# A change to a kernel

A Trainium2 kernel in raw Bass. Each change is traced through the code before it is run; then its result is given, and at the end why.

## The inputs

From the reference program:

~~~python
kernel_name = 'mk_macaron_d2_jaxref_r8_f95d7f'
~~~

The reference program's inputs, by name, type and shape:

~~~text
L0_attn_x: float32 [32, 256, 128]
L0_attn_Wq: float32 [128, 128]
L0_attn_bq: float32 [128]
L0_attn_Wd: float32 [128, 32]
L0_attn_bd: float32 [32]
L0_attn_Wu: float32 [32, 256]
L0_attn_bu: float32 [256]
L0_attn_Wo: float32 [128, 128]
L0_attn_bo: float32 [128]
L0_ffn_weight: float32 [128, 128]
L0_ffn_aux_weight1: float32 [128, 128]
L0_ffn_aux_weight2: float32 [128, 128]
L0_ffn_bias: float32 [128]
L1_attn_Q: float32 [64, 128, 16]
L1_attn_K: float32 [64, 128, 16]
L1_attn_V: float32 [64, 128, 16]
L1_attn_W: float32 [128, 64, 16]
L1_ffn_w_freq_real: float32 [128, 128]
L1_ffn_w_freq_imag: float32 [128, 128]
L1_ffn_bias: float32 [128]
~~~

## The kernel

This version passes the check below. Parts that the changes do not touch are left out, as marked.

~~~python
import concourse.bass as bass
import numpy as np
from concourse import mybir
from contextlib import ExitStack
F32 = mybir.dt.float32
F32R = mybir.dt.float32r
BF16 = mybir.dt.bfloat16
ALU = mybir.AluOpType
ACT = mybir.ActivationFunctionType
AX = mybir.AxisListType
B, T, D = 32, 256, 128
P = 128
TILES = B * T // P
BT = T // P
G = 16
GT = TILES // G
GB = B // G
GW = GT * D
H0, R = 16, 32
E0 = D // H0
H, DQ, DV = 16, 64, 64
PAIRS = H // 2
EPS = 1e-5
Z_EPS = 1e-6
MASKED = -3.0e38
SCORE_SCALE = 1.0 / D
OUT_SCALE = 1.0 / H
LEAD = 5
class Count:
    def __init__(self, i, step=1, base=0):
        self.i, self.step, self.base = i, step, base
    def __add__(self, n):
        return Count(self.i, self.step, self.base + n)
    __radd__ = __add__
    def __sub__(self, n):
        return self + -n
    def __mul__(self, n):
        return Count(self.i, self.step * n, self.base * n)
    __rmul__ = __mul__
def count(n):
    return n.i * n.step + n.base if isinstance(n, Count) else n
def phases(eng, plan, early={}):
    def turn(stages, t):
        for lead, f in stages:
            if 0 <= t + lead < G:
                f(t + lead, (t + lead) % 2)
    last = (G - LEAD) // 2
    before = []
# ... lines 49 to 63 left out
        before = stages
# ... lines 65 to 68 left out
def batches(eng, batch):
    batch(0, 0, first=True)
    batch(1, 1)
    with eng.bass.Fori(1, B // 2 - 1, engines=[eng.engine], head_slot={eng.engine: 0}) as i:
        for j in range(2):
            batch(Count(i, 2, j), j)
    batch(B - 2, 0)
    batch(B - 1, 1, last=True)
def has_batch(b):
    return isinstance(b, Count) or b < B
def above_0(n):
    return isinstance(n, Count) or n > 0
def build(nc, x, Wq, bq, Wd, bd, Wu, bu, Wo, bo, W1, W2, W3, ffn_bias, Q, K, V, W, w_re, w_im, fft_bias, dft, out):
    ctx = ExitStack()
    with ctx:
        def sb(name, shape, dt=F32):
            return ctx.enter_context(nc.sbuf_tensor(name, shape, dt))
        def sem(name):
            return ctx.enter_context(nc.semaphore(name))
# ... lines 88 to 97 left out
        FFN_B, FFT_B, KV_B = (0, 0, 1), (0, 1, 1), (1, 1, 2)
# ... lines 99 to 109 left out
        wz = sb("wz", [P, PAIRS, D])
        half_neg = sb("half_neg", [P, GT]); eps_t = sb("eps_t", [P, GT])
        bst = sb("bst", [P, 2, GT, 6]); mv = sb("mv", [P, 2, GT, 2])
        veps = sb("veps", [P, 2, GT]); rstd = sb("rstd", [P, 2, GT]); minus_1 = sb("minus_1", [P, GT])
        neg_mean = sb("neg_mean", [P, 2, GT]); shift = sb("shift", [P, 2, GT])
        act_pause = sb("act_pause", [P, 2])
        pause = sb("pause", [P, 7])
        z_bst = sb("z_bst", [P, BT, 6]); z_mv = sb("z_mv", [P, BT, 2]); z_veps = sb("z_veps", [P, BT])
        z_rstd = sb("z_rstd", [P, BT]); z_xn = sb("z_xn", [P, BT * D]); z_xT = sb("z_xT", [P, T])
        xn = sb("xn", [P, 2, GW])
        xT = sb("xT", [P, 2, GW])
        th = sb("th", [P, 2, GW])
        xl_hi = sb("xl_hi", [P, 2, GW], F32R); xl_lo = sb("xl_lo", [P, 2, GW], F32R)
        eq = sb("eq", [P, GW]); rq = sb("rq", [P, GW]); ek = sb("ek", [P, GT, P])
        phq = sb("phq", [P, 2, GW]); phk = sb("phk", [P, GT, P])
        vones = sb("vones", [P, GT, P + 1])
        cbd = sb("cbd", [P, GB, P + H0])
        den = sb("den", [P, GT, H0]); zr = sb("zr", [P, GT, H0])
        y0 = sb("y0", [P, GT, P]); yT0 = sb("yT0", [P, GW])
        x_hi = sb("x_hi", [P, 2, T], F32R); x_lo = sb("x_lo", [P, 2, T], F32R)
        qk_raw = sb("qk_raw", [P, 2 * T]); qk_odd = sb("qk_odd", [P, 2, P])
        qk_hi = sb("qk_hi", [P, 2, P + T], F32R); qk_lo = sb("qk_lo", [P, 2, P + T], F32R)
        neg_max = sb("neg_max", [P, 2, 4]); rsum = sb("rsum", [P, 2, 4]); rinv = sb("rinv", [P, 2, 4])
        pr = sb("pr", [P, 3, 2, 3, P])
        pT = sb("pT", [P, 2, 2, 3, P])
        vv = space[:, 0:2 * BT * H * DV].rearrange("p (r t n) -> p r t n", r=2, t=BT)
        y_ring = space[:, 2 * BT * H * DV:]
        yT = y_ring.rearrange("p (r a t) -> p r a t", r=2, a=PAIRS)
        ps = ctx.enter_context(nc.psum_tensor("ps", [P, 8, 512], F32))
        in_x = [sem(f"in_x{k}") for k in range(5)]; in_ffn = sem("in_ffn")
        in_small = sem("in_small"); in_bias = sem("in_bias"); in_ffn_bias = sem("in_ffn_bias"); in_wo = sem("in_wo"); in_rows = sem("in_rows"); in_qk = sem("in_qk"); in_v = sem("in_v"); in_w = sem("in_w")
        pool_const = sem("pool_const"); row_step = sem("row_step")
        su_pe = sem("su_pe"); su_ev = sem("su_ev"); su_row = sem("su_row"); bias_ready = sem("bias_ready")
        su_hi = sem("su_hi"); su_lo = sem("su_lo")
        stats_done = sem("stats_done"); mv_ready = sem("mv_ready")
        pool_step = sem("pool_step"); rstd_ready = sem("rstd_ready")
        shift_ready = sem("shift_ready"); neg_mean_ready = sem("neg_mean_ready")
        xn_ready = sem("xn_ready"); xn_act_ready = sem("xn_act_ready"); tr_done = sem("tr_done"); xT_ready = sem("xT_ready"); xllo_ready = sem("xllo_ready"); wlin_ready = sem("wlin_ready")
        mm_done = sem("mm_done"); th_ready = sem("th_ready"); x_ready = sem("x_ready")
        q_done = sem("q_done"); kv_done = sem("kv_done"); ek_ready = sem("ek_ready"); eq_ready = sem("eq_ready"); v0_ready = sem("v0_ready"); phk_ready = sem("phk_ready"); phq_ready = sem("phq_ready")
        ctx_done = sem("ctx_done"); cbd_ready = sem("cbd_ready"); nd_done = sem("nd_done")
        den_ready = sem("den_ready"); zr_ready = sem("zr_ready"); y0_ready = sem("y0_ready"); y0t_done = sem("y0t_done"); yT0_ready = sem("yT0_ready")
        qk_done = sem("qk_done"); qk_out = sem("qk_out"); qkhi_ready = sem("qkhi_ready"); qklo_ready = sem("qklo_ready")
        s_done = sem("s_done"); max_ready = sem("max_ready"); exp_ready = sem("exp_ready")
        rinv_ready = sem("rinv_ready"); pn_ready = sem("pn_ready"); pt_done = sem("pt_done")
        pTa_ready = sem("pTa_ready"); pTb_ready = sem("pTb_ready")
        pv_done = sem("pv_done"); y_ready = sem("y_ready")
        v_done = sem("v_done"); v_ready = sem("v_ready"); w_done = sem("w_done")
        xhi_ready = sem("xhi_ready"); xlo_ready = sem("xlo_ready")
        z_stats_done = sem("z_stats_done"); z_mv_ready = sem("z_mv_ready"); z_veps_ready = sem("z_veps_ready")
        z_rstd_ready = sem("z_rstd_ready"); z_xn_ready = sem("z_xn_ready"); z_tr_done = sem("z_tr_done")
        z_xT_ready = sem("z_xT_ready"); out_ready = sem("out_ready"); half_fft_ready = sem("half_fft_ready"); bo_added = sem("bo_added"); fft_added = sem("fft_added"); out_done = sem("out_done")
        block = ctx.enter_context(nc.Block())
        FFN_LOADS, SMALL_LOADS, BIAS_LOADS = 3, 8, 3
        X_LOADS = (0, 1, 2, 4, 6, G)
        def xg(g, t=0, n=GT):
            return x_all[:, bass.ds(count(g * GW + t * D), n * D)]
        def xb(b, t=0, n=BT):
            return x_all[:, bass.ds(count(b * (BT * D) + t * D), n * D)]
        LIN_Q, LIN_KV, LIN_C, LIN_N, LIN_O = 1, 2, 4, 5, 7
        kv = ps[:, LIN_KV:LIN_KV + 2, :].rearrange("p b (t n) -> p (b t) n", n=2 * P)
        num_den = ps[:, LIN_N:LIN_N + 2, :].rearrange("p b (t n) -> p (b t) n", n=2 * P)
        BANK_OUT = 5
        def y_turned(g):
            return LIN_O if isinstance(g, int) and g == G - 1 else 0
        BANK_QK, BANK_S, BANK_X, BANK_T, BANK_Y = 0, 1, 5, 6, 7
        FIRST_X_BANK, FIRST_V_BANKS = BANK_Y, (BANK_X, BANK_T)
        FFN1, LIN, FFN2, SPEC1 = range(4)
        SOFT = 4 * G
        ACT_TILES = {FFN1: 2, LIN: 3, FFN2: 2, SPEC1: 2}
        X_TURN, LN_TURN, W_TURN, V_TURN, Z_TURN = 2, 4, 3, 6, 6
        def pr_of(p):
            return 0 if p % 2 == 0 else 1 + p % PAIRS // 2 % 2
        W_STEPS = ((0, 6), (6, 12), (12, 16))
        QK_SCALES = (SCORE_SCALE, 1.0)
        @block.sync
        def _(sp):
            def tiles_of(a, b0, b1):
                return a[b0:b1].rearrange("b (t p) d -> p (b t) d", p=P)
            for k, (loaded, g0, g1) in enumerate(zip(in_x, X_LOADS, X_LOADS[1:])):
                sp.dma_start(x_all[:, g0 * GW:g1 * GW].rearrange("p (t d) -> p t d", d=D), tiles_of(x, g0 * GB, g1 * GB)).then_inc(loaded, 16)
                if k == 0:
                    for w, src in ((1, W2), (2, W3), (0, W1)):
                        sp.dma_start(w123_s[:, w, :], src).then_inc(in_ffn, 16)
                if k == 3:
                    for dst, src in ((bd_s[:], bd), (wdT_s[:], Wd), (wu_s[:], Wu), (wre_s[:], w_re), (wim_s[:], w_im),
                                     (dft_s[:].rearrange("p a d -> p (a d)"), dft), (wq_s[:], Wq)):
                        sp.dma_start(dst, src).then_inc(in_small, 16)
            sp.dma_start(wo_s[:], Wo).then_inc(in_wo, 16)
            sp.dma_start(bo_rows[:], bo.partition_broadcast(P)).then_inc(in_rows, 16)
            sp.dma_start(fft_rows[:], fft_bias.partition_broadcast(P)).then_inc(in_rows, 16)
            sp.dma_start(qk_weights[:, 0:H * DQ], Q).then_inc(in_qk, 16)
            sp.dma_start(qk_weights[:, H * DQ:], K).then_inc(in_qk, 16)
            sp.dma_start(v_weights, V).then_inc(in_v, 16)
            sp.dma_start(out_weights, W).then_inc(in_w, 16)
            with sp.Fori(0, G) as i:
                g = Count(i)
                sp.wait_ge(out_ready, count(GB * g + GB))
                sp.dma_start(out[bass.ds(count(g * GB), GB)].rearrange("b (t p) d -> p (b t) d", p=P),
                             xg(g).rearrange("p (t d) -> p t d", d=D)).then_inc(out_done, 16)
            sp.wait_ge(out_done, 16 * G)
        @block.gpsimd
        def _(pool):
            nc.gpsimd.memset(ident[:], 0.0).then_inc(pool_step, 1)
            nc.gpsimd.memset(mask[:], 0.0).then_inc(pool_step, 1)
            nc.gpsimd.memset(head_mask[:], 1.0).then_inc(pool_step, 1)
            nc.gpsimd.memset(half_neg[:], -0.5)
            nc.gpsimd.memset(eps_t[:], EPS)
            nc.gpsimd.memset(minus_1[:], -1.0)
            nc.gpsimd.memset(vones[:], 1.0)
            pool.wait_ge(pool_step, 3)
            nc.gpsimd.affine_select(out=ident[:], in_=ident[:], compare_op=ALU.not_equal, fill=1.0, base=0,
                                    pattern=[[-1, P]], channel_multiplier=1).then_inc(pool_const, 1)
            pool.wait_ge(pool_const, 1)
            nc.gpsimd.tensor_tensor(row_col[:], ident[:, 0:2], ident[:, 32:34], ALU.add).then_inc(row_step, 1)
            pool.wait_ge(row_step, 1)
            nc.gpsimd.tensor_tensor(row_col[:], row_col[:], ident[:, 64:66], ALU.add).then_inc(row_step, 1)
            pool.wait_ge(row_step, 2)
            nc.gpsimd.tensor_copy(row_of[:], row_col[:].unsqueeze(2).to_broadcast([P, 2, P])).then_inc(pool_const, 1)
            nc.gpsimd.affine_select(out=mask[:], in_=mask[:], compare_op=ALU.is_ge, fill=MASKED, base=P,
                                    pattern=[[-1, T]], channel_multiplier=1).then_inc(pool_const, 1)
            hm = head_mask[:].rearrange("p a (h e) -> p (a h) e", e=E0)
            nc.gpsimd.affine_select(out=hm, in_=hm, compare_op=ALU.is_ge, fill=0.0, base=0,
                                    pattern=[[0, GB], [-E0, H0], [0, E0]], channel_multiplier=1).then_inc(pool_step, 1)
            pool.wait_ge(pool_step, 4)
            nc.gpsimd.affine_select(out=hm, in_=hm, compare_op=ALU.is_ge, fill=0.0, base=E0 - 1,
                                    pattern=[[0, GB], [E0, H0], [0, E0]], channel_multiplier=-1).then_inc(pool_const, 1)
            POOL0 = 4
            def inv_std(n, j, w):
                pool.wait_ge(mv_ready, count(n + 1))
                if above_0(n - 1):
                    pool.wait_ge(xn_ready, count(n - 1))
                if w == GT and above_0(n - 1):
                    pool.wait_ge(xn_act_ready, count(n - 1))
                if w == GT:
                    nc.gpsimd.tensor_tensor(neg_mean[:, j, :], mv[:, j, :, 0], minus_1[:], ALU.mult).then_inc(neg_mean_ready, 1)
                nc.gpsimd.tensor_tensor(veps[:, j, 0:w], mv[:, j, 0:w, 1], eps_t[:, 0:w], ALU.add).then_inc(pool_step, 1)
                pool.wait_ge(pool_step, count(n + (POOL0 + 1)))
                nc.gpsimd.tensor_tensor(rstd[:, j, 0:w], veps[:, j, 0:w], half_neg[:, 0:w], ALU.pow).then_inc(rstd_ready, 1)
                if w == GT:
                    pool.wait_ge(rstd_ready, count(n + 1))
                    pool.wait_ge(neg_mean_ready, count(n + 1))
                    nc.gpsimd.tensor_tensor(shift[:, j, :], neg_mean[:, j, :], rstd[:, j, :], ALU.mult).then_inc(shift_ready, 1)
            def g_inv_std(phase):
                return lambda g, j: inv_std(g + phase * G, j, GT)
            def add_bo(g, j):
                if isinstance(g, int) and g == 0:
                    pool.wait_ge(in_rows, 32)
                    nc.gpsimd.tensor_tensor(half_fft[:], fft_rows[:], half_neg[:, 0:1].to_broadcast([P, D]), ALU.mult).then_inc(half_fft_ready, 1)
                pool.wait_ge(xn_ready, count(g + (G + 1)))
                pool.wait_ge(xn_act_ready, count(g + (G + 1)))
                x_of = xg(g).rearrange("p (t d) -> p t d", d=D)
                nc.gpsimd.tensor_tensor(x_of, x_of, bo_rows[:].unsqueeze(1).to_broadcast([P, GT, D]), ALU.add).then_inc(bo_added, 1)
            phases(pool, [[(5, g_inv_std(phase))] + [(3, add_bo)] * (phase == LIN) for phase in (FFN1, LIN, FFN2, SPEC1)])
            pool.wait_ge(half_fft_ready, 1)
            def add_fft_bias(b):
                pool.wait_ge(z_xn_ready, count(BT * b + BT))
                x_of = xb(b).rearrange("p (t d) -> p t d", d=D)
                nc.gpsimd.tensor_tensor(x_of, x_of, half_fft[:].unsqueeze(1).to_broadcast([P, BT, D]), ALU.subtract).then_inc(fft_added, 1)
            def scale_probs(n, j, buf):
                pool.wait_ge(rinv_ready, count(n + 1))
                r = rinv[:, j, :].rearrange("p (h q) -> p h q", h=2)
                nc.gpsimd.tensor_tensor(pr[:, buf, :, 0, :], pr[:, buf, :, 0, :],
                                        r[:, :, 0:1].to_broadcast([P, 2, P]), ALU.mult)
                nc.gpsimd.tensor_tensor(pr[:, buf, :, 1:3, :].rearrange("p h b k -> p h (b k)"),
                                        pr[:, buf, :, 1:3, :].rearrange("p h b k -> p h (b k)"),
                                        r[:, :, 1:2].to_broadcast([P, 2, 2 * P]), ALU.mult).then_inc(pn_ready, 1)
            def z_inv_std(b):
                pool.wait_ge(z_mv_ready, count(b + 1))
                if above_0(b):
                    pool.wait_ge(z_xn_ready, count(BT * b))
                nc.gpsimd.tensor_tensor(z_veps[:], z_mv[:, :, 1], eps_t[:, 0:BT], ALU.add).then_inc(z_veps_ready, 1)
                pool.wait_ge(z_veps_ready, count(b + 1))
                nc.gpsimd.tensor_tensor(z_rstd[:], z_veps[:], half_neg[:, 0:BT], ALU.pow).then_inc(z_rstd_ready, 1)
            inv_std(SOFT, 0, BT)
            inv_std(SOFT + 1, 1, BT)
            def batch(b, jb, first=False, last=False):
                for p in range(PAIRS):
                    scale_probs(b * PAIRS + p, p % 2, pr_of(p))
                    if p == LN_TURN and has_batch(b + 2):
                        inv_std(b + (SOFT + 2), jb, BT)
                    if p == Z_TURN and not first:
                        z_inv_std(b - 1)
                    if p == 1 and above_0(b - 1):
                        add_fft_bias(b - 2)
            batches(pool, batch)
            add_fft_bias(B - 2)
            z_inv_std(B - 1)
            add_fft_bias(B - 1)
        @block.vector
        def _(dve):
            steps = [0]
            def rowstep(ins):
                steps[0] += 1
                ins.then_inc(su_row, 1)
                dve.wait_ge(su_row, count(steps[0]))
            rowstep(nc.vector.memset(bias_bf[:], 0.0))
            def split(cur, n, at, w):
                for part in range(3):
                    piece = bias_bf[32 * part:32 * part + n, at:at + w]
                    rowstep(nc.vector.tensor_copy(piece, cur))
                    if part < 2:
                        nxt = rest[0:n, part, 0:w]
                        rowstep(nc.vector.tensor_copy(nxt, piece))
                        rowstep(nc.vector.tensor_tensor(nxt, cur, nxt, ALU.subtract))
                        cur = nxt
            def ffn_bias_parts():
                dve.wait_ge(in_ffn_bias, 16)
                split(ffn_row[:], 1, 0, D)
                nc.vector.memset(rest[:, 0, 0:1], 0.0).then_inc(bias_ready, 1)
            def other_biases():
                dve.wait_ge(su_ev, 4)
                nc.vector.tensor_tensor(wkv_lo[:], ps[:, 4, 0:2 * D], wkv_hi[:].bitcast(F32), ALU.subtract)
                nc.vector.tensor_tensor(wq_lo[:], wq_s[:], wq_hi[:].bitcast(F32), ALU.subtract).then_inc(wlin_ready, 1)
                dve.wait_ge(in_bias, 16 * BIAS_LOADS)
                dve.wait_ge(pool_const, 1)
                rowstep(nc.vector.tensor_scalar(row_scale[:], ident[0:2, 0:1], -0.5, 1.0, ALU.mult, ALU.add))
                rowstep(nc.vector.tensor_scalar(rows[:, 0:D], rows[:, 0:D], row_scale[:], ident[0:2, 1:2], ALU.mult, ALU.add))
                rowstep(nc.vector.tensor_tensor(rows[:], ps[0:2, 7, 0:2 * D], rows[:], ALU.add))
                split(rows[:], 2, D, 2 * D)
                nc.vector.memset(rest[:, 0, 0:1], 0.0).then_inc(bias_ready, 1)
            ffn_bias_parts()
            def stats(n, xs, w, j, x_at):
                if above_0(x_at):
                    dve.wait_ge(x_ready, count(x_at))
                for t in range(w):
                    last = nc.vector.bn_stats(bst[:, j, t, :], xs(t))
                last.then_inc(stats_done, 1)
                dve.wait_ge(stats_done, count(n + 1))
                nc.vector.memset(pause[:, 4:5], 0.0)
                for t in range(w):
                    last = nc.vector.bn_aggr(mv[:, j, t, :], bst[:, j, t, :])
                last.then_inc(mv_ready, 1)
            def normalise(n, xs, w, j):
                dve.wait_ge(rstd_ready, count(n + 1))
                if above_0(n - 1):
                    dve.wait_ge(tr_done, count(n - 1))
                for t in range(w):
                    last = nc.vector.tensor_scalar(xn[:, j, t * D:(t + 1) * D], xs(t), mv[:, j, t, 0:1],
                                                   rstd[:, j, t:t + 1], ALU.subtract, ALU.mult)
                last.then_inc(xn_ready, 1)
            def g_stats(phase):
                def f(g, j):
                    if phase == FFN1 and isinstance(g, int) and g in X_LOADS:
                        dve.wait_ge(in_x[X_LOADS.index(g)], 16)
                    stats(g + phase * G, lambda t: xg(g, t, 1), GT, j, 0 if phase == FFN1 else g + ((phase - 1) * G + 1))
                return f
            def g_norm(phase):
                return lambda g, j: normalise(g + phase * G, lambda t: xg(g, t, 1), GT - ACT_TILES[phase], j)
            def add_tanh(k):
                def f(g, j):
                    dve.wait_ge(th_ready, count(g + (k * G + 1)))
                    nc.vector.scalar_tensor_tensor(out=xg(g), in0=th[:, j, :], scalar=0.5, in1=xg(g),
                                                   op0=ALU.mult, op1=ALU.add).then_inc(x_ready, 1)
                return f
            def add_bank(done, base, bank):
                def f(g, j):
                    if base == G:
                        dve.wait_ge(bo_added, count(g + 1))
                    dve.wait_ge(done, count(g + (base + 1)))
                    nc.vector.tensor_tensor(xg(g), ps[:, bank(j), :], xg(g), ALU.add).then_inc(x_ready, 1)
                return f
            def phi_k(g, j):
                dve.wait_ge(v0_ready, count(g + 1))
                if above_0(g):
                    dve.wait_ge(ctx_done, count(g))
                nc.vector.scalar_tensor_tensor(out=phk[:], in0=ek[:], scalar=1.0, in1=kv[:, :, 0:P],
                                               op0=ALU.min, op1=ALU.max).then_inc(phk_ready, 1)
            def phi_q(g, j):
                dve.wait_ge(eq_ready, count(g + 1))
                if above_0(g - 1):
                    dve.wait_ge(nd_done, count(g - 1))
                nc.vector.scalar_tensor_tensor(out=phq[:, j, :], in0=eq[:], scalar=1.0, in1=rq[:],
                                               op0=ALU.min, op1=ALU.add).then_inc(phq_ready, 1)
            def x_lin_low(g, j):
                dve.wait_ge(xT_ready, count(g + (G + 1)))
                if isinstance(g, Count) or g >= 2:
                    dve.wait_ge(q_done, count(g - 1))
                    dve.wait_ge(kv_done, count(g - 1))
                nc.vector.tensor_tensor(xl_lo[:, j, :], ps[:, 0, :], xl_hi[:, j, :].bitcast(F32), ALU.subtract).then_inc(xllo_ready, 1)
            def context_mask(g, j):
                dve.wait_ge(ctx_done, count(g + 1))
                if above_0(g):
                    dve.wait_ge(nd_done, count(g))
                c = ps[:, LIN_C, :].rearrange("p (b n) -> p b n", b=GB)
                nc.vector.tensor_tensor(cbd[:, :, 0:P], c[:, :, 0:P], head_mask[:], ALU.mult)
                nc.vector.tensor_tensor(cbd[:, :, P:], head_mask[:].rearrange("p b (h e) -> p b h e", e=E0)[:, :, :, 0],
                                        c[:, :, P:P + 1].to_broadcast([P, GB, H0]), ALU.mult).then_inc(cbd_ready, 1)
            def z_and_y(g, j):
                dve.wait_ge(nd_done, count(g + 1))
                nc.vector.tensor_scalar(den[:], num_den[:, :, P:P + H0], Z_EPS, None, ALU.add).then_inc(den_ready, 1)
                dve.wait_ge(den_ready, count(g + 1))
                nc.vector.reciprocal(zr[:], den[:]).then_inc(zr_ready, 1)
                dve.wait_ge(zr_ready, count(g + 1))
                if above_0(g):
                    dve.wait_ge(y0t_done, count(g))
                nc.vector.tensor_tensor(y0[:].rearrange("p t (h e) -> p t h e", e=E0),
                                        num_den[:, :, 0:P].rearrange("p t (h e) -> p t h e", e=E0),
                                        zr[:].unsqueeze(3).to_broadcast([P, GT, H0, E0]), ALU.mult).then_inc(y0_ready, 1)
            def ln_soft_stats(b, j):
                stats(b + SOFT, lambda t: xb(b, t, 1), BT, j, 4 * G if above_0(b - 1) else 3 * G + 1)
            def ln_soft_norm(b, j):
                normalise(b + SOFT, lambda t: xb(b, t, 1), BT, j)
            def x_low(b, j, bank=BANK_X):
                dve.wait_ge(xhi_ready, count(b + 1))
                nc.vector.tensor_tensor(x_lo[:, j, :], ps[:, bank, 0:T], x_hi[:, j, :].bitcast(F32), ALU.subtract).then_inc(xlo_ready, 1)
            def z_xT_out(b, w_after=None):
                dve.wait_ge(z_tr_done, count(b + 1))
                if above_0(b):
                    dve.wait_ge(w_done, count(b + 1 if w_after is None else w_after))
                nc.vector.tensor_copy(z_xT[:], ps[:, BANK_X, T:2 * T]).then_inc(z_xT_ready, 1)
            def qk_low(n, j):
                dve.wait_ge(qkhi_ready, count(n + 1))
                if above_0(2 * n - 2):
                    dve.wait_ge(s_done, count(2 * n - 2))
                nc.vector.tensor_tensor(qk_lo[:, j], qk_raw[:, P:] if j == 0 else ps[:, BANK_QK, P:],
                                        qk_hi[:, j].bitcast(F32), ALU.subtract).then_inc(qklo_ready, 1)
            def mask_scores(n, j):
# ... lines 428 to 438 left out
            def inv_sum(n, j):
                dve.wait_ge(exp_ready, count(2 * n + 2))
                if above_0(n - 1):
                    dve.wait_ge(pn_ready, count(n - 1))
                nc.vector.reciprocal(rinv[:, j, :], rsum[:, j, :]).then_inc(rinv_ready, 1)
            def probs_T(n, j):
                dve.wait_ge(pt_done, count(n + 1))
                if above_0(n - 1):
                    dve.wait_ge(pv_done, count(n - 1))
                nc.vector.tensor_copy(pT[:, j].rearrange("p h b q -> p (h b q)")[:, 0:512],
                                      ps[:, BANK_T, :]).then_inc(pTa_ready, 1)
            def values_copy(b, j, c):
                dve.wait_ge(v_done, count(4 * b + (c + 1)))
                if c == 0:
                    if above_0(PAIRS * (b - 1)):
                        dve.wait_ge(pv_done, count(PAIRS * (b - 1)))
                nc.vector.tensor_copy(vv[:, j, c % 2, 512 * (c // 2):512 * (c // 2) + 512], ps[:, BANK_X, :]).then_inc(v_ready, 1)
            def add_z(b, w_after=None):
                dve.wait_ge(w_done, count(b + 1 if w_after is None else w_after))
                nc.vector.tensor_tensor(xb(b), ps[:, BANK_X, 0:BT * D], xb(b), ALU.add).then_inc(x_ready, 1)
            def add_spectral(b, w_after):
                dve.wait_ge(fft_added, count(b + 1))
                dve.wait_ge(w_done, count(w_after))
                nc.vector.tensor_tensor(xb(b), ps[:, BANK_X, BT * D:], xb(b), ALU.add).then_inc(out_ready, 1)
            def z_stats(b):
                dve.wait_ge(x_ready, count(b + (SOFT + 1)))
                nc.vector.memset(pause[:, 6:7], 0.0)
                for t in range(BT):
                    last = nc.vector.bn_stats(z_bst[:, t, :], xb(b, t, 1))
                last.then_inc(z_stats_done, 1)
                dve.wait_ge(z_stats_done, count(b + 1))
                nc.vector.memset(pause[:, 5:6], 0.0)
                for t in range(BT):
                    last = nc.vector.bn_aggr(z_mv[:, t, :], z_bst[:, t, :])
                last.then_inc(z_mv_ready, 1)
            def z_norm(b, t):
                if t == 0:
                    dve.wait_ge(z_rstd_ready, count(b + 1))
                    if above_0(b):
                        dve.wait_ge(z_tr_done, count(b))
                nc.vector.tensor_scalar(z_xn[:, t * D:(t + 1) * D], xb(b, t, 1), z_mv[:, t, 0:1],
                                        z_rstd[:, t:t + 1], ALU.subtract, ALU.mult).then_inc(z_xn_ready, 1)
            def qk_weights_low(s):
                dve.wait_ge(su_hi, 2 * s + 2)
                at = slice(s * H * DQ, (s + 1) * H * DQ)
                nc.vector.scalar_tensor_tensor(out=wqk_lo[:, s, :], in0=qk_weights[:, at], scalar=QK_SCALES[s],
                                               in1=wqk_hi[:, s, :].bitcast(F32), op0=ALU.mult, op1=ALU.subtract).then_inc(su_lo, 1)
            def v_weights_low():
                dve.wait_ge(su_hi, 6)
                nc.vector.tensor_tensor(v_lo[:], v_weights, v_hi[:].bitcast(F32), ALU.subtract).then_inc(su_lo, 1)
            def first_norm():
                ln_soft_norm(0, 0)
                ln_soft_stats(1, 1)
            phases(dve, [[(3, g_norm(FFN1)), (5, g_stats(FFN1)), (0, add_tanh(0))],
                         [(1, context_mask), (1, phi_q), (4, g_norm(LIN)), (5, g_stats(LIN)), (3, x_lin_low), (2, phi_k), (1, z_and_y),
                          (0, add_bank(mm_done, G, lambda j: LIN_O))],
                         [(3, g_norm(FFN2)), (5, g_stats(FFN2)), (0, add_tanh(1))],
                         [(3, g_norm(SPEC1)), (5, g_stats(SPEC1)), (0, add_bank(mm_done, 3 * G, lambda j: BANK_OUT + j))]],
                   early={(0, G - LEAD - 1): other_biases, (1, 1): lambda: qk_weights_low(0), (1, G - LEAD - 1): lambda: qk_weights_low(1), (2, -LEAD): v_weights_low,
                          (3, G - 3): lambda: ln_soft_stats(0, 0), (3, G - 2): first_norm, (3, G - 1): lambda: ln_soft_norm(1, 1)})
            x_low(0, 0, FIRST_X_BANK)
            qk_low(0, 0)
# ... lines 501 to 524 left out
                        qk_low(n + 2, 0)
                    if p == 0 and above_0(b - 1):
                        z_norm(b - 2, 1)
                    if p + 1 == LN_TURN + 3 and has_batch(b + 2):
                        ln_soft_norm(b + 2, jb)
                    if not (last and p == PAIRS - 2):
                        qk_low(n + 3, 1)
                    if p + 1 == W_TURN + 2 and not first:
                        add_z(b - 1)
                        if above_0(b - 1):
                            add_spectral(b - 2, b)
                    probs_T(n, 0)
                    inv_sum(n + 1, 1)
                    if not (last and p == PAIRS - 2):
                        mask_scores(n + 2, 0)
                        mask_scores(n + 3, 1)
            batches(dve, batch)
            z_norm(B - 2, 0)
            z_norm(B - 2, 1)
            z_xT_out(B - 2)
            probs_T(B * PAIRS - 1, 1)
            add_spectral(B - 2, B)
            add_z(B - 1, B + 1)
            z_stats(B - 1)
            z_norm(B - 1, 0)
            z_norm(B - 1, 1)
            z_xT_out(B - 1, B + 1)
            add_spectral(B - 1, B + 2)
        @block.scalar
        def _(act):
            for done, dst, src in ((in_ffn_bias, ffn_row[:], ffn_bias.unsqueeze(0)), (in_small, bq_col[:], bq.unsqueeze(1)),
                                   (in_bias, rows[0:1, 0:D], fft_bias.unsqueeze(0)), (in_bias, rows[0:1, D:2 * D], fft_bias.unsqueeze(0)),
                                   (in_bias, rows[1:2, :], bu.unsqueeze(0))):
                act.dma_start(dst, src).then_inc(done, 16)
            act.wait_ge(su_pe, 1)
            nc.scalar.copy(w23[:], ps[:, 2, 0:D]).then_inc(su_ev, 1)
            act.wait_ge(su_pe, 2)
            nc.scalar.copy(wc[:], ps[:, 3, 0:D]).then_inc(su_ev, 1)
            def spectral_halves_out():
                act.wait_ge(su_pe, 3)
                nc.scalar.copy(abT[:, 0, :], ps[:, 3, 0:D])
                nc.scalar.mul(abT[:, 1, :], ps[:, 3, D:2 * D], -1.0).then_inc(su_ev, 1)
            def small_out():
                act.wait_ge(su_pe, 4)
                nc.scalar.copy(wkv_hi[:], ps[:, 4, 0:2 * D])
                nc.scalar.copy(wq_hi[:], wq_s[:])
                nc.scalar.mul(circ[:], ps[:, 2, D:2 * D], 0.5 / D).then_inc(su_ev, 1)
            def qk_weights_high(s):
                act.wait_ge(in_qk, 32)
                for i in range(2):
                    at = slice(512 * i, 512 * i + 512)
                    nc.scalar.mul(wqk_hi[:, s, at], qk_weights[:, 1024 * s + 512 * i:1024 * s + 512 * i + 512], QK_SCALES[s]).then_inc(su_hi, 1)
            def v_weights_high():
                act.wait_ge(in_v, 16)
                for i in range(2):
                    at = slice(512 * i, 512 * i + 512)
                    nc.scalar.copy(v_hi[:, at], v_weights[:, at]).then_inc(su_hi, 1)
            def w_out():
                act.wait_ge(in_w, 16)
                for i in range(2):
                    nc.scalar.mul(wz[:, 4 * i:4 * i + 4, :].rearrange("p h d -> p (h d)"), out_weights[:, 512 * i:512 * i + 512],
                                  OUT_SCALE).then_inc(su_ev, 1)
            def act_norm(phase):
                def f(g, j):
                    n = g + phase * G
                    act.wait_ge(shift_ready, count(n + 1))
                    if above_0(n - 1):
                        act.wait_ge(tr_done, count(n - 1))
                    nc.scalar.copy(act_pause[:, j:j + 1], shift[:, j, 0:1])
                    for t in range(GT - ACT_TILES[phase], GT):
                        last = nc.scalar.activation(xn[:, j, t * D:(t + 1) * D], xg(g, t, 1), ACT.Identity,
                                                    bias=shift[:, j, t:t + 1], scale=rstd[:, j, t:t + 1])
                    last.then_inc(xn_act_ready, 1)
                return f
            def xT_out(phase):
                def f(g, j):
                    act.wait_ge(tr_done, count(g + (phase * G + 1)))
                    if phase == LIN and (isinstance(g, Count) or g >= 2):
                        act.wait_ge(q_done, count(g - 1))
                        act.wait_ge(kv_done, count(g - 1))
                    else:
                        if above_0(g + (phase * G - 1)):
                            act.wait_ge(mm_done, count(g + (phase * G - 1)))
                    if phase == LIN:
                        nc.scalar.copy(xl_hi[:, j, :], ps[:, 0, :]).then_inc(xT_ready, 1)
                    else:
                        nc.scalar.copy(xT[:, j, :], ps[:, j, :]).then_inc(xT_ready, 1)
                return f
            def tanh(phase, k):
                def f(g, j):
                    act.wait_ge(mm_done, count(g + (phase * G + 1)))
                    if above_0(g + (phase * G - 1)):
                        act.wait_ge(x_ready, count(g + (phase * G - 1)))
                    nc.scalar.activation(th[:, j, :], ps[:, BANK_OUT + j, :], ACT.Tanh).then_inc(th_ready, 1)
                return f
            def exp_k(g, j):
                act.wait_ge(kv_done, count(g + 1))
                if above_0(g):
                    act.wait_ge(phk_ready, count(g))
                nc.scalar.activation(ek[:], kv[:, :, 0:P], ACT.Exp, bias=-1.0).then_inc(ek_ready, 1)
            def values_lin(g, j):
                if above_0(g):
                    act.wait_ge(ctx_done, count(g))
                nc.scalar.copy(vones[:, :, 0:P], kv[:, :, P:2 * P]).then_inc(v0_ready, 1)
            def exp_q(g, j):
                act.wait_ge(q_done, count(g + 1))
                if above_0(g):
                    act.wait_ge(phq_ready, count(g))
                nc.scalar.activation(eq[:], ps[:, LIN_Q, :], ACT.Exp, bias=bq_col[:])
                nc.scalar.activation(rq[:], ps[:, LIN_Q, :], ACT.Relu, bias=bq_col[:]).then_inc(eq_ready, 1)
            def y0T_out(g, j):
                act.wait_ge(y0t_done, count(g + 1))
                act.wait_ge(mm_done, count(g + G))
                nc.scalar.copy(yT0[:], ps[:, y_turned(g), :]).then_inc(yT0_ready, 1)
            phases(act, [[(2, xT_out(FFN1)), (3, act_norm(FFN1)), (1, tanh(FFN1, 0))],
                         [(0, y0T_out), (4, act_norm(LIN)), (2, exp_k), (3, xT_out(LIN)), (2, values_lin), (2, exp_q)],
                         [(2, xT_out(FFN2)), (3, act_norm(FFN2)), (1, tanh(FFN2, 1))],
                         [(2, xT_out(SPEC1)), (3, act_norm(SPEC1))]],
                   early={(0, 0): spectral_halves_out, (0, G - LEAD - 1): small_out, (1, 0): lambda: qk_weights_high(0), (1, 1): lambda: qk_weights_high(1),
                          (1, G - LEAD - 1): v_weights_high, (2, -LEAD): w_out})
            def x_high(b, j, bank=BANK_X):
                act.wait_ge(tr_done, count(b + (SOFT + 1)))
                if above_0(2 * PAIRS * (b - 1)):
                    act.wait_ge(s_done, count(2 * PAIRS * (b - 1)))
                nc.scalar.copy(x_hi[:, j, :], ps[:, bank, 0:T]).then_inc(xhi_ready, 1)
            def qk_whole(n):
                act.wait_ge(qk_done, count(n + 1))
                if above_0(n - 1):
                    act.wait_ge(qklo_ready, count(n - 1))
                    act.wait_ge(s_done, count(2 * n - 2))
                nc.scalar.copy(qk_raw[:], ps[:, BANK_QK, :]).then_inc(qk_out, 1)
            def qk_high_even(n, evens):
                act.wait_ge(qk_out, count(evens))
                if above_0(2 * n - 2):
                    act.wait_ge(s_done, count(2 * n - 2))
                nc.scalar.copy(qk_hi[:, 0], qk_raw[:, P:]).then_inc(qkhi_ready, 1)
            def qk_high_odd(n):
                act.wait_ge(qk_done, count(n + 1))
                if above_0(2 * n - 2):
                    act.wait_ge(s_done, count(2 * n - 2))
                nc.scalar.copy(qk_odd[:], ps[:, BANK_QK, :].rearrange("p (s k) -> p s k", s=2)[:, :, 0:P])
                nc.scalar.copy(qk_hi[:, 1], ps[:, BANK_QK, P:]).then_inc(qkhi_ready, 1)
# ... lines 667 to 681 left out
            def probs_T(n, j):
                act.wait_ge(pt_done, count(n + 1))
                if above_0(n - 1):
                    act.wait_ge(pv_done, count(n - 1))
                nc.scalar.copy(pT[:, j].rearrange("p h b q -> p (h b q)")[:, 512:768], ps[:, BANK_Y, j * T:(j + 1) * T]).then_inc(pTb_ready, 1)
            def values_out(b, j, c, bank=BANK_X):
                act.wait_ge(v_done, count(4 * b + (c + 1)))
                if c == 0:
                    if above_0(PAIRS * (b - 1)):
                        act.wait_ge(pv_done, count(PAIRS * (b - 1)))
                nc.scalar.copy(vv[:, j, c % 2, 512 * (c // 2):512 * (c // 2) + 512], ps[:, bank, :]).then_inc(v_ready, 1)
            def y_out(b, jb, p, first=False):
                act.wait_ge(pv_done, count(b * PAIRS + p))
                if p == 1 and above_0(b - 1):
                    act.wait_ge(w_done, count(b - 1))
                at = jb * PAIRS + p - 1
                if at > 0:
                    nc.scalar.copy(y_ring[:, (at - 1) * T:(at + 1) * T], ps[:, BANK_Y, :]).then_inc(y_ready, 1)
                else:
                    if not first:
                        nc.scalar.copy(yT[:, 1, PAIRS - 1, :], ps[:, BANK_Y, 0:T])
                    nc.scalar.copy(yT[:, 0, 0, :], ps[:, BANK_Y, T:2 * T]).then_inc(y_ready, 1)
            def last_y_out():
                act.wait_ge(pv_done, B * PAIRS)
                nc.scalar.copy(yT[:, 1, PAIRS - 1, :], ps[:, BANK_Y, 0:T]).then_inc(y_ready, 1)
# ... lines 707 to 746 left out
        def _(pe):
            mm, tr = nc.tensor.matmul, nc.tensor.transpose
            def bias_rows(o, bias):
                row, at, n = bias
                mm(o.rearrange("p (t d) -> p t d", d=n * D), row_of[:, row, :],
                   bias_bf[:, at * D:(at + n) * D].unsqueeze(1).to_broadcast([P, o.shape[1] // (n * D), n * D]), start=True, stop=False,
                   skip_group_check=True)
# ... lines 754 to 758 left out
            def spectral_halves():
                pe.wait_ge(in_small, 16 * SMALL_LOADS)
                cos, sin, nsin = (dft_s[:, k, :] for k in range(3))
                mm(ps[:, 3, 0:D], wre_s[:], cos, start=True, stop=False, skip_group_check=True)
                mm(ps[:, 3, 0:D], wim_s[:], sin, start=False, stop=True, skip_group_check=True)
                mm(ps[:, 3, D:2 * D], wim_s[:], cos, start=True, stop=False, skip_group_check=True)
                mm(ps[:, 3, D:2 * D], wre_s[:], nsin, start=False, stop=True, skip_group_check=True).then_inc(su_pe, 1)
            def small_products():
                cos, sin = dft_s[:, 0, :], dft_s[:, 1, :]
                pe.wait_ge(su_ev, 3)
                mm(ps[:, 4, 0:2 * D], wdT_s[:], wu_s[:], start=True, stop=True)
                mm(ps[0:2, 7, 0:2 * D], bd_s[:], wu_s[:], start=True, stop=True)
                mm(ps[:, 2, D:2 * D], abT[:, 0, :], cos, start=True, stop=False, skip_group_check=True)
                mm(ps[:, 2, D:2 * D], abT[:, 1, :], sin, start=False, stop=True, skip_group_check=True).then_inc(su_pe, 1)
            pe.wait_ge(pool_const, 4)
            def transpose(phase):
                def f(g, j):
                    n = g + phase * G
                    pe.wait_ge(xn_ready, count(g + (phase * G + 1)))
                    pe.wait_ge(xn_act_ready, count(n + 1))
                    if phase == LIN and above_0(g):
                        pe.wait_ge(xllo_ready, count(g))
                        if above_0(g - 2):
                            pe.wait_ge(yT0_ready, count(g - 2))
                    elif phase == FFN2 and isinstance(g, int) and g == 0:
                        pe.wait_ge(xllo_ready, G)
                        pe.wait_ge(yT0_ready, G - 1)
                    elif phase == LIN or isinstance(g, int) and g == 0:
                        if above_0(n):
                            pe.wait_ge(xT_ready, count(n))
                    elif above_0(n - 1):
                        pe.wait_ge(xT_ready, count(n - 1))
                    if phase == FFN2 and isinstance(g, int) and g == 1:
                        pe.wait_ge(eq_ready, G)
                    for t in range(GT):
                        last = tr(ps[:, 0 if phase == LIN else j, t * P:(t + 1) * P], xn[:, j, t * D:(t + 1) * D], ident[:])
                    last.then_inc(tr_done, 1)
                return f
            def product(phase, w, bias, freed, before):
                def f(g, j):
                    pe.wait_ge(xT_ready, count(g + (phase * G + 1)))
                    if phase == FFN1 and isinstance(g, int) and g == 0:
                        pe.wait_ge(bias_ready, 1)
                    if phase == FFN2 and isinstance(g, int) and g == 0:
                        pe.wait_ge(y0_ready, G)
                    if above_0(g + (before - 1)):
                        pe.wait_ge(freed, count(g + (before - 1)))
                    bank = ps[:, BANK_OUT + j, :]
                    bias_rows(bank, bias)
                    for t in range(GT):
                        last = mm(bank[:, t * D:(t + 1) * D], xT[:, j, t * P:(t + 1) * P], w, start=False, stop=True,
                                  skip_group_check=True)
                    last.then_inc(mm_done, 1)
                return f
            def keys_values(g, j):
                pe.wait_ge(xllo_ready, count(g + 1))
                if above_0(g):
                    pe.wait_ge(v0_ready, count(g))
                    pe.wait_ge(phk_ready, count(g))
                if isinstance(g, int) and g == 0:
                    pe.wait_ge(su_ev, 4)
                    pe.wait_ge(wlin_ready, 1)
# ... lines 821 to 830 left out
            def queries(g, j):
                if above_0(g):
                    pe.wait_ge(eq_ready, count(g))
                o = ps[:, LIN_Q, :]
                mm(o, wq_hi[:], xl_hi[:, j, :], start=True, stop=False, skip_group_check=True)
                mm(o, wq_hi[:], xl_lo[:, j, :], start=False, stop=False, skip_group_check=True)
                mm(o, wq_lo[:], xl_hi[:, j, :], start=False, stop=True, skip_group_check=True).then_inc(q_done, 1)
            def lin_context(g, j):
                pe.wait_ge(phk_ready, count(g + 1))
                if above_0(g):
                    pe.wait_ge(cbd_ready, count(g))
                for b in range(GB):
                    for t in range(BT):
                        last = mm(ps[:, LIN_C, b * 2 * P:b * 2 * P + P + 1], phk[:, b * BT + t, :], vones[:, b * BT + t, :],
                                  start=(t == 0), stop=(t == BT - 1))
                last.then_inc(ctx_done, 1)
            def lin_outputs(g, j):
                pe.wait_ge(cbd_ready, count(g + 1))
                pe.wait_ge(phq_ready, count(g + 1))
                if isinstance(g, int) and g == 0:
                    pe.wait_ge(th_ready, G)
                if above_0(g):
                    pe.wait_ge(y0_ready, count(g))
                for t in range(GT):
                    last = mm(num_den[:, t, 0:P + H0], phq[:, j, t * P:(t + 1) * P], cbd[:, t // BT, :],
                              start=True, stop=True, skip_group_check=True)
                last.then_inc(nd_done, 1)
            def y0_transpose(g, j):
                pe.wait_ge(y0_ready, count(g + 1))
                if y_turned(g) == LIN_O:
                    pe.wait_ge(x_ready, count(g + G))
                else:
                    pe.wait_ge(xllo_ready, count(g + 3) if isinstance(g, Count) else min(g + 3, G))
                for t in range(GT):
                    last = tr(ps[:, y_turned(g), t * P:(t + 1) * P], y0[:, t, :], ident[:])
                last.then_inc(y0t_done, 1)
            def lin_project_out(g, j):
                pe.wait_ge(yT0_ready, count(g + 1))
                pe.wait_ge(x_ready, count(g + G))
                if isinstance(g, int) and g == 0:
                    pe.wait_ge(in_wo, 16)
                for t in range(GT):
                    last = mm(ps[:, LIN_O, t * D:(t + 1) * D], yT0[:, t * P:(t + 1) * P], wo_s[:], start=True, stop=True,
                              skip_group_check=True)
                last.then_inc(mm_done, 1)
            phases(pe, [[(2, transpose(FFN1)), (1, product(FFN1, wc[:], FFN_B, th_ready, 0))],
                        [(2, keys_values), (3, transpose(LIN)), (0, lin_project_out), (1, lin_outputs), (2, queries), (2, lin_context),
                         (1, y0_transpose)],
                        [(2, transpose(FFN2)), (1, product(FFN2, wc[:], FFN_B, th_ready, G))],
                        [(2, transpose(SPEC1)), (1, product(SPEC1, circ[:], FFT_B, x_ready, 3 * G))]],
                   early={(0, -1): spectral_halves, (0, 1): small_products})
            def x_transpose(b, j, bank=BANK_X):
                pe.wait_ge(xn_ready, count(b + (SOFT + 1)))
                for t in range(BT):
                    last = tr(ps[:, bank, t * P:(t + 1) * P], xn[:, j, t * D:(t + 1) * D], ident[:])
                last.then_inc(tr_done, 1)
            def qk_product(n, p, jb, j):
                of_pair = slice(p * 2 * DQ, (p + 1) * 2 * DQ)
                for s in range(2):
                    o = ps[:, BANK_QK, s * T:(s + 1) * T]
                    mm(o, wqk_hi[:, s, of_pair], x_hi[:, jb, :], start=True, stop=False, skip_group_check=True)
                    mm(o, wqk_hi[:, s, of_pair], x_lo[:, jb, :], start=False, stop=False, skip_group_check=True)
                    last = mm(o, wqk_lo[:, s, of_pair], x_hi[:, jb, :], start=False, stop=True, skip_group_check=True)
                last.then_inc(qk_done, 1)
# ... lines 895 to 909 left out
            def probs_transpose(n, j, buf, y_calls):
                pe.wait_ge(pn_ready, count(n + 1))
                if above_0(n):
                    pe.wait_ge(pTa_ready, count(n))
                for k in range(6):
                    if k == 4 and above_0(n):
                        pe.wait_ge(pTb_ready, count(n))
                        pe.wait_ge(y_ready, count(y_calls))
                    to = ps[:, BANK_T, k * P:(k + 1) * P] if k < 4 else ps[:, BANK_Y, j * T + (k - 4) * P:j * T + (k - 3) * P]
                    last = tr(to, pr[:, buf, k // 3, k % 3, :], ident[:])
                last.then_inc(pt_done, 1)
            def values(b, j, c, bank=BANK_X):
                at = slice(512 * (c // 2), 512 * (c // 2) + 512)
                tok = slice((c % 2) * P, (c % 2 + 1) * P)
                mm(ps[:, bank, :], x_hi[:, j, tok], v_hi[:, at], start=True, stop=False, skip_group_check=True)
                mm(ps[:, bank, :], x_hi[:, j, tok], v_lo[:, at], start=False, stop=False, skip_group_check=True)
                mm(ps[:, bank, :], x_lo[:, j, tok], v_hi[:, at], start=False, stop=True, skip_group_check=True).then_inc(v_done, 1)
            def products(n, p, jb, j, half):
                pe.wait_ge(pTa_ready, count(n + 1))
                pe.wait_ge(pTb_ready, count(n + 1))
                for kt in range(BT):
                    for k in range(2):
                        h = 2 * p + k
                        last = mm(ps[k * DV:(k + 1) * DV, BANK_Y, half * T + kt * P:(half + 1) * T], vv[:, jb, kt, h * DV:(h + 1) * DV],
                                  pT[:, j, k, 0:2, :] if kt == 0 else pT[:, j, k, 2, :], start=(kt == 0), stop=(kt == 1),
                                  skip_group_check=True)
                last.then_inc(pv_done, 1)
            def project_out(b, j, steps, only=False):
                pe.wait_ge(y_ready, count(PAIRS // 2 * (b + 1) + 1))
                for k in range(*steps):
                    t, p = k // PAIRS, k % PAIRS
                    last = mm(ps[:, BANK_X, t * D:(t + 1) * D], yT[:, j, p, t * P:(t + 1) * P], wz[:, p, :],
                              start=(p == 0), stop=(p == PAIRS - 1), skip_group_check=True)
                if (only or not above_0(b)) and steps[1] == BT * PAIRS:
                    last.then_inc(w_done, 1)
            def spectral_transpose(b):
                pe.wait_ge(z_xn_ready, count(BT * b + BT))
                for t in range(BT):
                    last = tr(ps[:, BANK_X, T + t * P:T + (t + 1) * P], z_xn[:, t * D:(t + 1) * D], ident[:])
                last.then_inc(z_tr_done, 1)
            def spectral_product(b):
                o = ps[:, BANK_X, BT * D:]
                for t in range(BT):
                    last = mm(o[:, t * D:(t + 1) * D], z_xT[:, t * P:(t + 1) * P], circ[:], start=True, stop=True,
                              skip_group_check=True)
                last.then_inc(w_done, 1)
# ... lines 956 to 968 left out
            def batch(b, jb, first=False, last=False):
                for p in range(PAIRS):
# ... lines 971 to 995 left out
                    if p == V_TURN and not last:
                        pe.wait_ge(xlo_ready, count(b + 2))
                        if not first:
                            pe.wait_ge(x_ready, count(b + SOFT))
                        if above_0(b - 1):
                            pe.wait_ge(out_ready, count(b - 1))
# ... lines 1002 to 1029 left out
_INS = ["L0_attn_x", "L0_attn_Wq", "L0_attn_bq", "L0_attn_Wd", "L0_attn_bd", "L0_attn_Wu", "L0_attn_bu",
        "L0_attn_Wo", "L0_attn_bo", "L0_ffn_weight", "L0_ffn_aux_weight1", "L0_ffn_aux_weight2", "L0_ffn_bias",
        "L1_attn_Q", "L1_attn_K", "L1_attn_V", "L1_attn_W", "L1_ffn_w_freq_real", "L1_ffn_w_freq_imag", "L1_ffn_bias"]
def dft_tables():
    a = 2 * np.pi / D * (np.arange(D)[:, None] * np.arange(D)[None, :] % D)
    return np.concatenate([np.cos(a), np.sin(a), -np.sin(a)], axis=1).astype(np.float32)
# ... lines 1036 to 1049 left out
def kernel(**inputs):
# ... lines 1051 to 1054 left out
    for name in _INS:
        a = np.ascontiguousarray(laid_out(name, inputs[name]))
        arrays[name] = a
        args.append(nc.dram_tensor(name, a.shape, mybir.dt.from_np(a.dtype), kind="ExternalInput").ap())
    arrays["dft"] = dft_tables()
    args.append(nc.dram_tensor("dft", (D, 3 * D), F32, kind="ExternalInput").ap())
    args.append(nc.dram_tensor("out", (B, T, D), F32, kind="ExternalOutput").ap())
# ... lines 1062 to 1065 left out
~~~

## The check

Each version is built for the chip and then run in the instruction-level simulator with its race detector on. The run must end, and the outputs must be finite and agree with the reference within bounds. A version can fail by a data race, a semaphore race, a deadlock, NaN or inf, wrong values, a read of memory that it has not written, or a refusal by the build. The simulator fills memory that was never written with NaN and refuses most reads of bytes that still belong to an earlier tile. The race detector takes semaphore waits and drains, with what follows from them, as order. Queue order serves between TensorE's matmuls and transposes, except in the row-tile case below; on another engine it does not order a compute instruction's write after an earlier compute instruction's read, whatever the distance. It also counts as data races, when nothing orders them, two engines on one PSUM bank and 32-partition quadrant, reads included; two matmuls from different row tiles of one tiling mode into one bank and quadrant; and two Pool instructions in which different Q7 cores both read or both write the same 16 partitions, the cores being counted from each operand's start partition. A wait on an engine's compute instruction covers its earlier compute instructions. Most reads of SBUF or PSUM bytes last written under another tensor's name are refused, padding included.

## Change 1, to the kernel above

~~~diff
--- before.py
+++ after.py
@@ -176,7 +176,7 @@
         FIRST_X_BANK, FIRST_V_BANKS = BANK_Y, (BANK_X, BANK_T)
         FFN1, LIN, FFN2, SPEC1 = range(4)
         SOFT = 4 * G
-        ACT_TILES = {FFN1: 2, LIN: 3, FFN2: 2, SPEC1: 2}
+        ACT_TILES = {FFN1: (2, 3), LIN: (3, 3), FFN2: (2, 3), SPEC1: (3, 3)}
         X_TURN, LN_TURN, W_TURN, V_TURN, Z_TURN = 2, 4, 3, 6, 6
         def pr_of(p):
             return 0 if p % 2 == 0 else 1 + p % PAIRS // 2 % 2
@@ -355,7 +355,7 @@
                     stats(g + phase * G, lambda t: xg(g, t, 1), GT, j, 0 if phase == FFN1 else g + ((phase - 1) * G + 1))
                 return f
             def g_norm(phase):
-                return lambda g, j: normalise(g + phase * G, lambda t: xg(g, t, 1), GT - ACT_TILES[phase], j)
+                return lambda g, j: normalise(g + phase * G, lambda t: xg(g, t, 1), GT - ACT_TILES[phase][j], j)
             def add_tanh(k):
                 def f(g, j):
                     dve.wait_ge(th_ready, count(g + (k * G + 1)))
@@ -591,7 +591,7 @@
                     if above_0(n - 1):
                         act.wait_ge(tr_done, count(n - 1))
                     nc.scalar.copy(act_pause[:, j:j + 1], shift[:, j, 0:1])
-                    for t in range(GT - ACT_TILES[phase], GT):
+                    for t in range(GT - ACT_TILES[phase][j], GT):
                         last = nc.scalar.activation(xn[:, j, t * D:(t + 1) * D], xg(g, t, 1), ACT.Identity,
                                                     bias=shift[:, j, t:t + 1], scale=rstd[:, j, t:t + 1])
                     last.then_inc(xn_act_ready, 1)
~~~

### Trace

1. The hunks in order.
 - Hunk 1 turns each `ACT_TILES` entry into a pair indexed by `j`: FFN1 (2,3), LIN (3,3), FFN2 (2,3), SPEC1 (3,3).
 - Hunk 2 changes the DVE tile count in `g_norm`, which touches `xn`, `mv`, `rstd` and `xn_ready`.
 - Hunk 3 changes the ACT tile range in `act_norm`, which touches `xn`, `xg`, `shift`, `rstd` and `xn_act_ready`.

2. Do the halves still tile the group? TILES = 64 and G = 16, so GT = 4. With 2, DVE writes tiles 0,1 and ACT 2,3. With 3, DVE writes tile 0 and ACT 1,2,3. Neither range is empty, so `last` is bound. `j` is `(t + lead) % 2`, and `act_pause[:, j:j + 1]` and `BANK_OUT + j` use it as a plain integer, so tuple indexing works. Both engines pick the same entry for a group.

3. Is `xn` covered? `transpose` waits `xn_ready` and `xn_act_ready` for n+1, so all four tiles are present. Both writers wait `tr_done` ≥ n-1, so the transpose of n-2 is finished before slot j is rewritten. In FFN1, SPEC1 and FFN2, ownership of tile 1 alters. That older ACT write is ordered through `xn_act_ready` to PE, then `tr_done`. At n = 64, DVE writes tiles 0,1 after `tr_done` ≥ 63, which includes the transpose of n = 62 and hence ACT's write. This closes.

4. Is `xg` safe under the extra ACT reads? ACT waits `shift_ready` n+1, which follows the statistics and therefore the load or the previous `x_ready`. `add_tanh` and `add_bank` come after the product, which follows the transpose that waited for ACT. `add_bo` waits `xn_act_ready` directly. No gap there.

5. Is `rstd` safe inside the four phases? ACT now reads `rstd[:, j, 1:4]`. For w = GT, the Pool waits `xn_act_ready` ≥ n-1 before rewriting slot j, so ACT's reads for n-2 are complete. `shift` has the same guard. This holds through n = 63.

6. The softmax part calls `inv_std(SOFT, 0, BT)`, n = 64, w = 2. It writes `rstd[:, 0, 0:2]`. The guard `if w == GT and above_0(n - 1)` skips the `xn_act_ready` wait. The last ACT reader of slot 0 is SPEC1 g = 14, n = 62. Formerly it read columns 2,3, disjoint from 0:2. Now it reads columns 1,2,3, so column 1 overlaps the Pool write. Which remaining wait orders them?

7. The Pool waits `mv_ready` ≥ 65 and `xn_ready` ≥ 63. The second covers only DVE's norm of n = 62. Its previous `xn_act_ready` wait, from n = 63, was ≥ 62, covering ACT n ≤ 61. `mv_ready` 65 comes from `ln_soft_stats(0, 0)`, the `early` hook at turn 13 of SPEC1. The body of `phases` is partly left out, so the hook's position within the turn is not printed. Its name and the use of a hook at (3, G-1), rather than a call after `phases`, point to the start of the turn.

8. At the start of turn 13, DVE has passed `add_bank` g = 12 (`mm_done` ≥ 61). PE's turn 11 ran `transpose` 13, then `product` 12, which proves only ACT n = 61. `transpose` 14, which waits for ACT n = 62, belongs to PE turn 12. DVE's norm of g = 15 waits `tr_done` ≥ 62, meaning transposes n ≤ 61. The x_ready wait of the hook is 49. No chain reaches ACT n = 62.

9. Would the hook at the turn's end differ? There `add_bank` 13 waits `mm_done` ≥ 62; `product` 13 follows `transpose` 14, and the chain would close. The result depends on that placement.

10. The second slot: `inv_std(65, 1, BT)` waits `xn_ready` ≥ 64 and `mv_ready` ≥ 66. `first_norm` at turn 14 waits `tr_done` ≥ 63, covering ACT n = 62, but not n = 63, which reads `rstd[:, 1, 1]`. With an early hook, `add_bank` 13 adds nothing for n = 63. The same exposure appears again.

11. Is `mv` or `veps` similarly exposed? ACT reads neither. Operands are fp32 [P,1] scalars in SBUF, as before; no space changes. No wait value changed, so no deadlock is introduced.

12. Weighing: the arithmetic is algebraically unchanged and finite. The fault met first is the Pool write of `rstd[:, 0, 0:2]` for n = 64 against ACT's read of `rstd[:, 0, 1]` for n = 62, with no semaphore chain between two engines that the Trainium skill's architecture overview says synchronise only through semaphores. The forecast is a data race, with the hook's unseen place as the remaining doubt.

Verdict before the run: it fails with a data race (chance of passing: 10 in 100).

### Result

The version failed with a data race.

~~~text
RaceCondition: Single-core race (core 0)
WRITE(rstd) without proper synchronization with prior op READ(rstd) which is Activation instruction #428, but this WRITE is only synchronized with Activation instructions through #425.
Prior Instruction I-4319 : ACT Activation out=[dt.float32@xn_set+128:[[1024, 128], [1, 128]]] in=[dt.float32@x_all_set+7296:[[8192, 128], [1, 128]], dt.float32@shift_set+1:[[8, 128], [1, 1]], dt.float32@rstd_set+1:[[8, 128], [1, 1]], 0] func=ActivationFunctionType.Identity 
Current Instruction I-654 :  PL TensorTensor wait:S[pool_step]>=69 out=[dt.float32@rstd_set:[[8, 128], [1, 2]]] in=[dt.float32@veps_set:[[8, 128], [1, 2]], dt.float32@half_neg_set:[[4, 128], [1, 2]]] op=AluOpType.pow  update:S[rstd_ready]++1
~~~

## Trying a fix

Steps 6 to 8 found this fault. `pool_step>=69` marks n = 64, whose `pow` writes `rstd_set` columns 0 and 1. Activation #428 reads `rstd_set+1` and `x_all_set+7296`, group 14 tile 1, so n = 62; Pool is synchronized only through #425. Step 10's n = 65 needs the same cure: Pool must wait for ACT's last reads.

~~~diff
--- before.py
+++ after.py
@@ -282,5 +282,7 @@
                 pool.wait_ge(z_veps_ready, count(b + 1))
                 nc.gpsimd.tensor_tensor(z_rstd[:], z_veps[:], half_neg[:, 0:BT], ALU.pow).then_inc(z_rstd_ready, 1)
+            pool.wait_ge(xn_act_ready, SOFT - 1)
             inv_std(SOFT, 0, BT)
+            pool.wait_ge(xn_act_ready, SOFT)
             inv_std(SOFT + 1, 1, BT)
             def batch(b, jb, first=False, last=False):
~~~

`xn_act_ready` rises once per group to 64. Waiting for 63 covers ACT n = 62 and waiting for 64 covers n = 63, so both slots are free before Pool writes them, and later writes follow. Both counts are reachable: ACT needs `shift_ready` 63 and 64, already given, and no `rstd_ready` 65. Waiting inside `inv_std` for every n would exceed 64 and deadlock. The remaining risk is a hidden second race in left-out lines. Chance of passing: 93 in 100.

The patched version passed the check.

The run confirms that the two waits leave no race the check can see; the patched version was not run on a chip. The patch cures the fault and keeps every entry of the new `ACT_TILES`. It orders slightly more than the fault needs: the `veps` add of each of the two calls now waits too, though only the `pow` writes `rstd`. The wait for `SOFT` was not tested alone, so its need is not proven.

## Why change 1 failed

The rule comes from the architecture overview of the Trainium skill: engines synchronise only through semaphores. SPEC1's old entry 2 kept ACT on columns 2 and 3, disjoint from the softmax call's 0:2, and that alone protected these lines while `w == GT` skipped the `xn_act_ready` wait.

On a chip (not run) the Pool could replace the scale before ACT reads it and give wrong normalised values, so the hazard is real.

The trace in hindsight. The forecast was right, by the right cause. Steps 6 to 8 decided it, and the recounts of 61, 62, 63 and 65 hold.

Step 5 is too broad: "ACT now reads `rstd[:, j, 1:4]`" is false for FFN1 and FFN2 with j = 0, where entry 2 still gives columns 2:4. Its guard argument is unaffected.

Steps 7 to 9 rested on the left-out body of `phases` for the hook's place. The result settles that doubt for n = 62: no ordering reaches that read.

Step 10's second exposure, n = 65 against ACT's n = 63, is likely, as the message does not name it. The patched version closes it with `xn_act_ready` ≥ 64.

To carry over. When a change moves tiles from one engine to another, recheck every guard that was left out because the column ranges were disjoint, above all at a phase boundary where a narrower call reuses the same slots.
